# A change to a kernel

A Trainium2 kernel in raw Bass. Each change is traced through the code before it is run; then its result is given, and at the end why.

## The inputs

From the reference program:

~~~python
kernel_name = 'mk_flamingo_gated_d1_seqx_r8_7cd998'
~~~

The reference program's inputs, by name, type and shape:

~~~text
x: float32 [32, 56, 128]
ctx_1024: float32 [32, 1500, 128]
g_xattn: float32 [1]
g_ffn: float32 [1]
L0_xattn_qkv_w: float32 [384, 128]
L0_xattn_qkv_b: float32 [384]
L0_xattn_sa_out_w: float32 [128, 128]
L0_xattn_sa_out_b: float32 [128]
L0_xattn_in_proj_w: float32 [384, 128]
L0_xattn_in_proj_b: float32 [384]
L0_xattn_mha_out_w: float32 [128, 128]
L0_xattn_mha_out_b: float32 [128]
L0_xattn_lin1_w: float32 [512, 128]
L0_xattn_lin1_b: float32 [512]
L0_xattn_lin2_w: float32 [128, 512]
L0_xattn_lin2_b: float32 [128]
L0_xattn_ln1_g: float32 [128]
L0_xattn_ln1_b: float32 [128]
L0_xattn_ln2_g: float32 [128]
L0_xattn_ln2_b: float32 [128]
L0_xattn_ln3_g: float32 [128]
L0_xattn_ln3_b: float32 [128]
L0_ffn_router_w: float32 [4, 128, 4]
L0_ffn_router_b: float32 [4, 4]
L0_ffn_ln_g: float32 [4, 4, 128]
L0_ffn_ln_b: float32 [4, 4, 128]
L0_ffn_w1: float32 [4, 4, 128, 512]
L0_ffn_b1: float32 [4, 4, 512]
L0_ffn_w2: float32 [4, 4, 512, 128]
L0_ffn_b2: float32 [4, 4, 128]
~~~

## The kernel

This version passes the check below. Parts that the changes do not touch are left out, as marked.

~~~python
import concourse.bass as bass
from concourse import mybir
from contextlib import ExitStack
B, NQ, NKEY, C = 32, 56, 1500, 128
HEADS, HD = 8, 16
FF = 512
LAYERS, EXPERTS = 4, 4
TOK = B * NQ
P = 128
TP = PAIR = 2 * NQ
TILES = TOK // TP
KT, KP = 12, 125
QW = HEADS * NQ
NCH = 4
TPS = KT // NCH
SW = TPS * KP
RW = NKEY // TPS
CB = 8
CW = CB * NQ
CHUNKS = TOK // CW
CT = CW // TP
FT = FF // P
MS = 64.0
IS = 1024.0
COLUMNS = 8 + FT + LAYERS * EXPERTS
ROWS = 3 * P + LAYERS * EXPERTS + 2
EPS = 1e-5
WS = 64.0
def flamingo_block(nc, x, ctx_n, ctx_t, squares, columns, per_head, rows, dense, moe_columns, w1, w2, b2, out):
    f32, f16 = mybir.dt.float32, mybir.dt.float16
    ALU, ACT, AX = mybir.AluOpType, mybir.ActivationFunctionType, mybir.AxisListType
    add, sub, mul = ALU.add, ALU.subtract, ALU.mult
    es = ExitStack()
    with es:
        def sb(name, shape, dt=f32):
            return es.enter_context(nc.sbuf_tensor(name, shape, dt))
        def sem(name):
            return es.enter_context(nc.semaphore(name))
# ... lines 39 to 61 left out
        b1_s = moe_columns_s[:, 2 * LAYERS * EXPERTS:].rearrange("p (l k) -> p l k", l=LAYERS)
        rw_hi = sb("rw_hi", [P, LAYERS * EXPERTS], f16)
        rw_lo = sb("rw_lo", [P, LAYERS * EXPERTS], f16)
        rw_sum = sb("rw_sum", [P, LAYERS, EXPERTS])
        m_sa = sb("m_sa", [P, P])
        a_qk = sb("a_qk", [P, HEADS, P])
        a_vo = sb("a_vo", [P, HEADS, P])
        q_bias = sb("q_bias", [P, HEADS])
        x_tm = sb("x_tm", [P, TILES, P])
        y_tm = sb("y_tm", [P, TILES, P])
        z_tm = sb("z_tm", [P, TILES, P])
        f_t = sb("f_t", [P, TOK])
        stats = sb("stats", [P, CT, 6])
        mv = sb("mv", [P, CT, 2])
        ln_var, ln_neg, ln_scale, ln_shift = (sb(n, [P, 3, TILES]) for n in ("ln_var", "ln_neg", "ln_scale", "ln_shift"))
        q_region = sb("q_region", [P, B * QW])
        q_parts = q_region[:, :].bitcast(f16).rearrange("p (b s w) -> p b s w", b=B, s=2)
        ctx_sum = q_region[:, :].rearrange("p (b h n) -> p b h n", b=B, h=HEADS)
        n32 = [v[:].rearrange("p t c -> p (t c)")[:, 0:KT * P] for v in (y_tm, z_tm)]
        t32 = [sb(f"t32_{i}", [P, NKEY]) for i in range(2)]
        n_hi = [sb(f"n_hi{i}", [P, KT, P], f16) for i in range(2)]
        n_lo = [sb(f"n_lo{i}", [P, KT, P], f16) for i in range(2)]
        TPAD = NKEY + 4
        t_hi = [sb(f"t_hi{i}", [P, TPAD], f16) for i in range(2)]
        t_lo = [sb(f"t_lo{i}", [P, TPAD], f16) for i in range(2)]
        p32 = [sb(f"p32_{i}", [P, TPS, QW]) for i in range(2)]
        p_hi = [sb(f"p_hi{i}", [P, TPS, QW], f16) for i in range(2)]
        p_lo = [sb(f"p_lo{i}", [P, TPS, QW], f16) for i in range(2)]
        nmax = sb("nmax", [P, NCH])
        shift_d = [sb(f"shift_d{i}", [P, QW], f16) for i in range(2)]
        p_sum = [sb(f"p_sum{i}", [P, QW]) for i in range(2)]
        inv_sum = sb("inv_sum", [P, NCH])
        inv_parts = sb("inv_parts", [P, 2, NCH], f16)
        inv_diag = sb("inv_diag", [P, 2, QW], f16)
        w1_raw = sb("w1_raw", [P, EXPERTS, FF])
        w2_raw = sb("w2_raw", [P, EXPERTS * FT, P])
        def part(buf, words, dt=f32):
            v = buf[:].rearrange("p a b -> p (a b)") if len(buf.shape) == 3 else buf[:]
            v = v[:, 0:words] if v.dtype is f32 else v[:, 0:2 * words].bitcast(f32)
            return v if dt is f32 else v.bitcast(dt)
        def region(chunk, words, dt=f32, at=0):
            v = q_region[:, chunk * CB * QW + at:chunk * CB * QW + at + words]
            return v if dt is f32 else v.bitcast(dt)
        EW, HW = EXPERTS * FF // 2, FT * CW
        ffh = [region(c, HW).rearrange("p (q n) -> p q n", q=FT) for c in range(CHUNKS)]
        xt_hi, xt_lo = region(0, TOK // 2, f16, HW), region(0, TOK // 2, f16, HW + TOK // 2)
        h32 = [region(1 + i, HW, at=HW).rearrange("p (q n) -> p q n", q=FT) for i in range(2)]
        h_hi = [region(0, HW // 2, f16, i * HW // 2).rearrange("p (q n) -> p q n", q=FT) for i in range(2)]
        h_lo = [region(1, HW // 2, f16, i * HW // 2).rearrange("p (q n) -> p q n", q=FT) for i in range(2)]
        w1_hi = [part(p32[0], EW, f16), region(2, EW, f16)]
        w1_lo = [part(p32[1], EW, f16), region(3, EW, f16)]
        w2_hi = [part(t32[0], EW, f16), region(3, EW, f16, EW)]
        w2_lo = [part(t32[1], EW, f16), region(3, EW, f16, 2 * EW)]
        y_grp, z_grp = (part(p_hi[i], CT * P).rearrange("p (t c) -> p t c", t=CT) for i in (1, 0))
        b2_raw = [part(v, EXPERTS * P) for v in (n_lo[0], n_lo[1], t_lo[0], t_lo[1])]
        b2_parts = [part(v, EXPERTS * P, f16)[:, k * EXPERTS * P:(k + 1) * EXPERTS * P] for v in n_hi for k in range(2)]
        b1_fold = [sb(f"b1_fold{i}", [P, EXPERTS * FT]) for i in range(2)]
        te = [TP, CT, EXPERTS]
        pairs = [TP, CT, EXPERTS, EXPERTS]
        e_stats_s = sb("e_stats_s", [P, CT, 6])
        (m_sum, m_diff, v_sum, e_neg, e_mean, e_var, e_scale, e_shift, gap) = (
            sb(n, [P, CT]) for n in ("m_sum", "m_diff", "v_sum", "e_neg", "e_mean", "e_var", "e_scale", "e_shift", "gap"))
        lg, rank, best, second, picked, halves = (
            sb(n, [P, CT, EXPERTS]) for n in ("lg", "rank", "best", "second", "picked", "halves"))
        e_stds, lg_biases = sb("e_stds", [P, 2, CT]), sb("lg_biases", [P, 2, CT, EXPERTS])
        larger, equal = sb("larger", [P, CT, EXPERTS, EXPERTS]), sb("equal", [P, CT, EXPERTS, EXPERTS])
        lower = sb("lower", [P, EXPERTS, EXPERTS])
        comb_s = sb("comb_s", [P, CHUNKS, CT, EXPERTS])
        psum = es.enter_context(nc.psum_tensor("psum", [P, 8, 512], f32))
        bank = [psum[:, i, :] for i in range(8)]
        max_scores = psum[0:PAIR, 0:TPS, 0:RW]
        x_loaded = [sem(f"x_loaded{c}") for c in range(CHUNKS)]
        fold_loaded, w_loaded, moe_loaded = (sem(n) for n in ("fold_loaded", "w_loaded", "moe_loaded"))
        t_loaded = [sem(f"t_loaded{i}") for i in range(2)]
        n_loaded = [sem(f"n_loaded{i}") for i in range(2)]
        w1_loaded, w2_loaded = sem("w1_loaded"), sem("w2_loaded")
        consts_made, pool_step = sem("consts_made"), sem("pool_step")
        vec_step = sem("vec_step")
        heads_folded = sem("heads_folded")
        folds_mm, folds_done, gates_done, rows_gated = (sem(n) for n in ("folds_mm", "folds_done", "gates_done", "rows_gated"))
        var_ready, scale_ready, normed = ([sem(f"{n}{k}") for k in range(5)] for n in ("var_ready", "scale_ready", "normed"))
        y_tr, y_tr_evac, sa_mm, sa_added, z_tr, z_tr_evac = (sem(n) for n in ("y_tr", "y_tr_evac", "sa_mm", "sa_added", "z_tr", "z_tr_evac"))
        q_mm, q_hi_done, q_lo_done = sem("q_mm"), sem("q_hi_done"), sem("q_lo_done")
        max_mm, max_read, shift_ready = sem("max_mm"), sem("max_read"), sem("shift_ready")
        score_mm, phi_done, plo_done, p_added = sem("score_mm"), sem("phi_done"), sem("plo_done"), sem("p_added")
        pv_mm, ctx_copied, p_sum_mm, inv_ready, inv_diag_ready = (sem(n) for n in ("pv_mm", "ctx_copied", "p_sum_mm", "inv_ready", "inv_diag_ready"))
        inv_mm, sum_done = sem("inv_mm"), sem("sum_done")
        thi_done, tlo_done, nhi_done, nlo_done = sem("thi_done"), sem("tlo_done"), sem("nhi_done"), sem("nlo_done")
        x_biased = sem("x_biased")
        ca_mm, ca_added, ca_back, x2_tr, x2_tr_evac = (sem(n) for n in ("ca_mm", "ca_added", "ca_back", "x2_tr", "x2_tr_evac"))
        ff_back = sem("ff_back")
        ff1_mm, ff1_act, ff2_mm, ff2_added = sem("ff1_mm"), sem("ff1_act"), sem("ff2_mm"), sem("ff2_added")
        w_split, b1_mm, b1_done = sem("w_split"), sem("b1_mm"), sem("b1_done")
        b2_cleared, b2_loaded, b2_ready = sem("b2_cleared"), sem("b2_loaded"), sem("b2_ready")
        hid_mm, gelu_done, hhi_done, hlo_done = sem("hid_mm"), sem("gelu_done"), sem("hhi_done"), sem("hlo_done")
        y_mm, acc_done, y_saved = sem("y_mm"), sem("acc_done"), sem("y_saved")
        e_stats, e_normed, e_step, route_step = (sem(n) for n in ("e_stats", "e_normed", "e_step", "route_step"))
        xt_mm, xthi_done, xtlo_done, logit_mm = (sem(n) for n in ("xt_mm", "xthi_done", "xtlo_done", "logit_mm"))
        lg_ready, gap_ready, gate_tanh, comb_ready = (sem(n) for n in ("lg_ready", "gap_ready", "gate_tanh", "comb_ready"))
        out_ready, out_stored = sem("out_ready"), sem("out_stored")
        fold_loads = [(per_head_s[:], per_head), (squares_s[:], squares), (columns_s[:], columns),
                      (rows_s[:], rows.to_broadcast([P, ROWS]))]
        LN_IN, LN_ONE, LN_TWO, LN_THREE, LN_OUTER = range(5)
        LN_SLOT = (0, 1, 0, 1, 2)
        BR = 32
        def chunk(c):
            return slice(CT * c, CT * (c + 1)) if is_int(c) else bass.ds(c * CT, CT)
        def tiles_of(bank_i):
            return bank[bank_i][0:TP, :].rearrange("p (t c) -> p t c", t=CT)
        def last_count(l, g, e):
            return g * EXPERTS + (CHUNKS * EXPERTS * l + e)
        def expert_groups(engine, body):
            for l in range(LAYERS):
                peeled = 2 if l == LAYERS - 1 else 1
                for g in range(peeled):
                    body(l, g)
                with engine.Fori(peeled, CHUNKS) as g:
                    body(l, g)
        def chained(engine, s, base):
            done = [0]
            def link(ins):
                done[0] += 1
                ins.then_inc(s, 1)
                engine.wait_ge(s, base + done[0])
            return link
        def router_terms(m):
            slot = m % 2 if is_int(m) and m < CHUNKS else 0
            return e_stds[0:TP, slot, :], lg_biases[0:TP, slot, :, :]
        def follower(l, g):
            if is_int(g, 0):
                return CHUNKS * l + CHUNKS - 1, l, CHUNKS - 1
            if l == LAYERS - 1:
                return None
            return g + (CHUNKS * (l + 1) - 1), l + 1, g - 1
        block = es.enter_context(nc.Block())
        def seq_pairs(engine, step):
            step(0, 0)
            step(1, 1)
            with engine.Fori(1, B // 2 - 1) as i:
                for par in range(2):
                    step(i * 2 + par, par)
            step(B - 2, 0)
            step(B - 1, 1)
        def is_int(b, v=None):
            return type(b) is int and (v is None or b == v)
        def before(b, par, j):
            return (b, par, j - 1) if j else (b - 1, 1 - par, NCH - 1)
        ADDS = KT - 1
        def adds(b, j):
            return b * ADDS + (TPS * (j + 1) - 1)
        def context_sums(b):
            return ctx_sum[:, b, :, :] if is_int(b) else ctx_sum[:, bass.ds(b, 1), :, :].rearrange("p o h n -> p (o h) n")
        @block.sync
        def _(sp):
# ... lines 216 to 220 left out
            def load_t(b, par):
                if not is_int(b) or b >= 2:
                    sp.wait_ge(tlo_done, (b - 1) * NCH)
                sp.dma_start(t32[par][:], ctx_t[b] if is_int(b) else ctx_t[bass.ds(b, 1), :, :].rearrange("o p n -> (o p) n")).then_inc(t_loaded[par], 16)
            def load_n(b, par):
                if not is_int(b) or b >= 2:
                    sp.wait_ge(nlo_done, b - 1)
                else:
                    sp.wait_ge(z_tr, CHUNKS)
                sp.dma_start(n32[par][0:KP, :], ctx_n[b] if is_int(b) else ctx_n[bass.ds(b, 1), :, :].rearrange("o p n -> (o p) n")).then_inc(n_loaded[par], 16)
# ... lines 231 to 255 left out
        def _(pool):
            steps = [0]
            def step(ins):
                steps[0] += 1
                ins.then_inc(pool_step, 1)
                pool.wait_ge(pool_step, steps[0])
# ... lines 262 to 272 left out
            for i in range(2):
                nc.gpsimd.memset(t_hi[i][:, NKEY:TPAD], 0.0).then_inc(consts_made, 1)
                nc.gpsimd.memset(t_lo[i][:, NKEY:TPAD], 0.0).then_inc(consts_made, 1)
            T = nc.gpsimd.tensor_tensor
            def scale(k, c):
                at = LN_SLOT[k], slice(CT * c, CT * (c + 1))
                pool.wait_ge(var_ready[k], c + 1)
                step(T(ln_scale[0:TP, *at], ln_var[0:TP, *at], neghalf[0:TP, :], ALU.pow))
                T(ln_shift[0:TP, *at], ln_neg[0:TP, *at], ln_scale[0:TP, *at], mul).then_inc(scale_ready[k], 1)
# ... lines 282 to 288 left out
            def split_piece(l, k):
                s, e = l % 2, k % EXPERTS
                first = k < EXPERTS
                raw = w1_raw[:, e, :] if first else w2_raw[:, e * FT:(e + 1) * FT, :].rearrange("p q c -> p (q c)")
                hi, lo = (w1_hi[s], w1_lo[s]) if first else (w2_hi[s], w2_lo[s])
                cols = slice(e * FF, (e + 1) * FF)
                gain = moe_g_s[:, EXPERTS * l + e:EXPERTS * l + e + 1] if first else 1.0
                nc.gpsimd.tensor_scalar(hi[:, cols], raw, gain, WS, mul, mul)
                step(nc.gpsimd.tensor_scalar(raw, raw, gain, WS, mul, mul))
                last = nc.gpsimd.tensor_tensor(lo[:, cols], raw, hi[:, cols], sub)
                last.then_inc(w_split, 1)
            def split_share(l, g):
                for k in (2 * g, 2 * g + 1):
                    split_piece(l, k)
            def split_ready(l):
                if l == 0:
                    pool.wait_ge(moe_loaded, 16)
                pool.wait_ge(w1_loaded, 16 * (l + 1))
                pool.wait_ge(w2_loaded, 16 * (l + 1))
                pool.wait_ge(b1_mm, l + 1)
                if l == 0:
                    pool.wait_ge(tlo_done, B * NCH)
                elif l == 1:
                    pool.wait_ge(ff2_mm, CHUNKS)
                else:
                    pool.wait_ge(y_mm, CHUNKS * EXPERTS * (l - 1))
            def split_n(b, par):
                pool.wait_ge(nhi_done, b + 1)
                nc.gpsimd.tensor_tensor(n_lo[par][0:KP, :, :].rearrange("p t c -> p (t c)"), n32[par][0:KP, :],
                                        n_hi[par][0:KP, :, :].rearrange("p t c -> p (t c)"), sub).then_inc(nlo_done, 1)
            def sequence(b, par):
                total = p_sum[par][0:KP, :]
                for j in range(NCH):
                    for i in range(TPS):
                        t = TPS * j + i
                        if t == 0:
                            continue
                        pool.wait_ge(phi_done, b * KT + (t + 1))
                        tile = p32[j % 2][0:KP, i, :]
                        if t == 1:
                            if not (is_int(b) and b < 2):
                                pool.wait_ge(p_sum_mm, b - 1)
                            nc.gpsimd.tensor_tensor(total, p32[0][0:KP, 0, :], tile, add).then_inc(p_added, 1)
                        else:
                            pool.wait_ge(p_added, b * ADDS + (t - 1))
                            nc.gpsimd.tensor_tensor(total, total, tile, add).then_inc(p_added, 1)
                    if j == 1 and not is_int(b, B - 1):
                        split_n(b + 1, 1 - par)
                    if is_int(b, B - 1):
                        if j == 0:
                            split_ready(0)
                        for k in ((0,), (1,), (), (2, 3))[j]:
                            split_piece(0, EXPERTS + k)
# ... lines 342 to 346 left out
            TS = nc.gpsimd.tensor_scalar
            E_LINKS = 6
# ... lines 349 to 374 left out
            PIECES = ((0, 1), (2,), (3,), (), ())
# ... lines 376 to 387 left out
            def group(l, g):
                f = follower(l, g)
                if f is None:
                    return
                if l == 0 and g == 0:
                    normalise_e(f[0], f[1], lambda i: y_tm[0:TP, CT * f[2] + i, :])
# ... lines 394 to 406 left out
        def _(act):
            for dst, src in fold_loads:
                act.dma_start(dst, src).then_inc(fold_loaded, 16)
            def normalise(k, c, src, dst):
                act.wait_ge(scale_ready[k], c + 1)
                for i in range(CT):
                    t = CT * c + i
                    last = nc.scalar.activation(dst[0:TP, t, :], src(t, i), ACT.Identity, bias=ln_shift[0:TP, LN_SLOT[k], t:t + 1],
                                                scale=ln_scale[0:TP, LN_SLOT[k], t:t + 1])
                last.then_inc(normed[k], 1)
            def gained(c, bank_i, gain, s):
                a = {} if gain is None else {"scale": gain[:, 0:1], "bias": gain[:, 1:2]}
                nc.scalar.activation(f_t[:, c * CW:(c + 1) * CW], bank[bank_i][:, 0:CW], ACT.Identity, **a).then_inc(s, 1)
            def high_queries(c, h0, h1):
                for h in range(h0, h1):
                    k = c * HEADS + h
                    act.wait_ge(q_mm, k + 1)
                    nc.scalar.activation(q_parts[:, c * CB:(c + 1) * CB, 0, h * NQ:(h + 1) * NQ],
                                         bank[4 + k % 4][:, 0:CW].rearrange("p (b n) -> p b n", b=CB), ACT.Identity,
                                         bias=q_bias[:, h:h + 1]).then_inc(q_hi_done, 1)
            def split_t(b, par, j):
                if j == 0:
                    act.wait_ge(t_loaded[par], 16 * (b // 2 + 1) if is_int(b) else (b - par) * 8 + 16)
                nc.scalar.copy(t_hi[par][:, j * SW:(j + 1) * SW], t32[par][:, j * SW:(j + 1) * SW]).then_inc(thi_done, 1)
            def copy_sums(b):
                act.wait_ge(pv_mm, b * NCH + NCH)
                nc.scalar.copy(context_sums(b), bank[6][:, 0:QW].rearrange("p (h n) -> p h n", h=HEADS)).then_inc(ctx_copied, 1)
            def split_n(b, par):
                act.wait_ge(n_loaded[par], 16 * (b // 2 + 1) if is_int(b) else (b - par) * 8 + 16)
                nc.scalar.copy(n_hi[par][0:KP, :, :].rearrange("p t c -> p (t c)"), n32[par][0:KP, :]).then_inc(nhi_done, 1)
# ... lines 437 to 441 left out
            def heads_out(k, dst, first_bank, factor):
                act.wait_ge(folds_mm, k + 1)
                for i in range(2):
                    last = nc.scalar.activation(dst[:, 4 * i:4 * i + 4, :], bank[first_bank + i][:, :].rearrange("p (h c) -> p h c", h=4),
                                                ACT.Copy, scale=factor)
                last.then_inc(heads_folded, 1)
# ... lines 448 to 469 left out
            def sequence(b, par):
                for j in range(NCH):
                    ring = j % 2
                    if j == 1 and not is_int(b, 0):
                        copy_sums(b - 1)
                    if not (is_int(b, 0) and j < 2):
                        act.wait_ge(pv_mm, b * NCH + (j - 1))
                        act.wait_ge(p_added, adds(b, j - 2) if j >= 2 else adds(b - 1, j + 2))
                    for i in range(TPS):
                        t = TPS * j + i
                        act.wait_ge(score_mm, b * KT + (t + 1))
                        nc.scalar.activation(p32[ring][0:KP, i, :], bank[3 + i][0:KP, 0:QW], ACT.Exp)
                        nc.scalar.activation(p_hi[ring][0:KP, i, :], bank[3 + i][0:KP, 0:QW], ACT.Exp).then_inc(phi_done, 1)
                    if not (is_int(b) and b >= B - 2):
                        split_t(b + 2, par, j)
                    if j == 1 and not is_int(b, B - 1):
                        split_n(b + 1, 1 - par)
            seq_pairs(act, sequence)
            copy_sums(B - 1)
            def split_xt(m, g):
                act.wait_ge(xt_mm, m + 1)
                nc.scalar.copy(xt_hi[:, bass.ds(g * CW, CW)], bank[6][:, 0:CW]).then_inc(xthi_done, 1)
            def gate(m):
                act.wait_ge(gap_ready, m + 1)
                nc.scalar.activation(gap[0:TP], gap[0:TP], ACT.Tanh, scale=0.5).then_inc(gate_tanh, 1)
            def bank_tiles(i_bank):
                return lambda t, i: bank[i_bank][0:TP, i * P:(i + 1) * P]
            for s in range(CHUNKS + 1):
                if s >= 1:
# ... lines 499 to 530 left out
                    act.wait_ge(y_mm, u - 1)
                nc.scalar.copy(h_hi[par], h32[par]).then_inc(hhi_done, 1)
            def group(l, g):
                f = follower(l, g)
                start = l == 0 and is_int(g, 0)
                for e in range(EXPERTS):
                    if e == 3 and f is not None and not start:
                        split_xt(f[0], f[2])
                    unit(l, g, e)
                    if start:
                        if e == 0:
                            normalise(LN_THREE, CHUNKS - 1, bank_tiles(5), z_tm)
                            gate(CHUNKS - 3)
                        if e == 1:
                            split_xt(CHUNKS - 2, CHUNKS - 2)
                            normalise(LN_OUTER, CHUNKS - 1, lambda t, i: x_tm[0:TP, t, :], y_tm)
                        if e == 2:
                            gate(CHUNKS - 2)
                        if e == 3:
                            split_xt(f[0], f[2])
                    if e == 3 and f is not None:
                        gate(f[0])
            expert_groups(act, group)
        @block.vector
        def _(dve):
            steps = [0]
            def step(ins):
                steps[0] += 1
                ins.then_inc(vec_step, 1)
                dve.wait_ge(vec_step, steps[0])
            V = nc.vector
            def variances(k, c, src):
                for i in range(CT):
                    last = V.bn_stats(stats[0:TP, i, :], src(CT * c + i, i))
                step(last)
                for i in range(CT):
                    last = V.bn_aggr(mv[0:TP, i, :], stats[0:TP, i, :])
                step(last)
                at = LN_SLOT[k], slice(CT * c, CT * (c + 1))
                V.tensor_scalar(ln_neg[0:TP, *at], mv[0:TP, :, 0], -1.0, None, mul)
                V.tensor_scalar(ln_var[0:TP, *at], mv[0:TP, :, 1], EPS, None, add).then_inc(var_ready[k], 1)
            for c in range(CHUNKS):
                dve.wait_ge(x_loaded[c], 16)
                variances(LN_IN, c, lambda t, i: x_tm[0:TP, t, :])
            dve.wait_ge(fold_loaded, 16 * len(fold_loads))
            dve.wait_ge(folds_mm, 1)
            V.tensor_tensor(sa_bias, bank[3][:, 128:256], sa_bias, add)
            V.tensor_copy(m_sa[:], bank[3][:, 0:128]).then_inc(folds_done, 1)
            V.tensor_tensor(ca_bias, bank[3][:, 256:257], ca_bias, add)
            V.tensor_copy(rw_sum[:].rearrange("p l e -> p (l e)"), bank[3][:, 260:276])
            V.tensor_scalar(q_bias[:], bank[3][:, 280:288], HD ** -0.5, None, mul)
            step(V.tensor_scalar(rw_s, rw_s, WS, None, mul))
            step(V.tensor_copy(rw_hi[:], rw_s))
            V.tensor_tensor(rw_lo[:], rw_s, rw_hi[:], sub).then_inc(folds_done, 1)
            dve.wait_ge(folds_done, 2)
            def low_queries(c, h0, h1):
                for h in range(h0, h1):
                    k = c * HEADS + h
                    dve.wait_ge(q_hi_done, k + 1)
                    V.scalar_tensor_tensor(out=q_parts[:, c * CB:(c + 1) * CB, 1, h * NQ:(h + 1) * NQ],
                                           in0=bank[4 + k % 4][:, 0:CW].rearrange("p (b n) -> p b n", b=CB), scalar=q_bias[:, h:h + 1],
                                           in1=q_parts[:, c * CB:(c + 1) * CB, 0, h * NQ:(h + 1) * NQ],
                                           op0=add, op1=sub).then_inc(q_lo_done, 1)
            def split_t(b, par, j):
                dve.wait_ge(thi_done, b * NCH + (j + 1))
                V.tensor_tensor(t_lo[par][:, j * SW:(j + 1) * SW], t32[par][:, j * SW:(j + 1) * SW],
                                t_hi[par][:, j * SW:(j + 1) * SW], sub).then_inc(tlo_done, 1)
            def maximum(b, par, j):
                dve.wait_ge(max_mm, b * NCH + (j + 1))
                V.tensor_reduce(out=nmax[0:PAIR, j:j + 1],
                                in_=max_scores, axis=AX.XY, op=ALU.max).then_inc(max_read, 1)
                dve.wait_ge(max_read, b * NCH + (j + 1))
                if j == 0 and not (is_int(b) and b < 2):
                    dve.wait_ge(score_mm, (b - 1) * KT)
                V.tensor_scalar(shift_d[par][0:PAIR, j * PAIR:(j + 1) * PAIR], ident_h[0:PAIR, 0:PAIR],
                                nmax[0:PAIR, j:j + 1], -1.0 / MS, mul, mul).then_inc(shift_ready, 1)
            def fold_b1(l, bank_i):
                dve.wait_ge(b1_mm, l + 1)
                V.tensor_tensor(b1_fold[l % 2][:], bank[bank_i][:, 256:256 + EXPERTS * FT], b1_s[:, l, :], add).then_inc(b1_done, 1)
            dve.wait_ge(consts_made, 8)
            for s in range(CHUNKS + 2):
                if s < CHUNKS:
                    dve.wait_ge(normed[LN_IN], s + 1)
                    step(V.tensor_tensor(z_tm[0:TP, chunk(s), :], y_tm[0:TP, chunk(s), :],
                                         sa_bias[0:TP, None, :].to_broadcast([TP, CT, P]), add))
                if s >= 2:
                    low_queries(s - 2, 0, HEADS // 2)
                if s < CHUNKS:
                    dve.wait_ge(sa_mm, s + 1)
                    V.tensor_tensor(z_tm[0:TP, chunk(s), :], tiles_of(1), z_tm[0:TP, chunk(s), :], add).then_inc(sa_added, 1)
                    dve.wait_ge(sa_added, s + 1)
                if s == CHUNKS + 1:
                    maximum(0, 0, 0)
                if s >= 2:
                    low_queries(s - 2, HEADS // 2, HEADS)
                if s == CHUNKS + 1:
                    maximum(0, 0, 1)
                if s < CHUNKS:
                    variances(LN_ONE, s, lambda t, i: z_tm[0:TP, t, :])
                if s < 2:
                    for j in range(NCH):
                        split_t(s, s, j)
                if s == 1:
                    dve.wait_ge(gates_done, 1)
                    V.tensor_scalar(g3_row, g3_row, gates[:, 0:1], None, mul)
                    V.tensor_scalar(b3_row, b3_row, gates[:, 0:1], None, mul).then_inc(rows_gated, 1)
            def low_probs(b, j):
                ring = j % 2
                dve.wait_ge(phi_done, b * KT + TPS * (j + 1))
                V.tensor_tensor(p_lo[ring][0:KP, :, :].rearrange("p t w -> p (t w)"),
                                p32[ring][0:KP, :, :].rearrange("p t w -> p (t w)"),
                                p_hi[ring][0:KP, :, :].rearrange("p t w -> p (t w)"), sub).then_inc(plo_done, 1)
            def invert(b):
                dve.wait_ge(p_sum_mm, b + 1)
                link = chained(dve, inv_ready, b * 4)
                link(V.reciprocal(inv_sum[0:PAIR, :], bank[7][0:PAIR, QW:QW + NCH]))
                link(V.tensor_scalar(inv_sum[0:PAIR, :], inv_sum[0:PAIR, :], IS, None, mul))
                link(V.tensor_scalar(inv_parts[0:PAIR, 0, :], inv_sum[0:PAIR, :], 1.0, None, mul))
                link(V.tensor_tensor(inv_parts[0:PAIR, 1, :], inv_sum[0:PAIR, :], inv_parts[0:PAIR, 0, :], sub))
                blocks = [PAIR, 2 * NCH, PAIR]
                V.tensor_tensor(inv_diag[0:PAIR, :, :].rearrange("p s (j w) -> p (s j) w", j=NCH),
                                ident_h[0:PAIR, None, 0:PAIR].to_broadcast(blocks),
                                inv_parts[0:PAIR, :, :].rearrange("p s j -> p (s j)")[:, :, None].to_broadcast(blocks),
                                mul).then_inc(inv_diag_ready, 1)
            def divide(b):
                dve.wait_ge(inv_mm, b + 1)
                dve.wait_ge(ctx_copied, b + 1)
                o = context_sums(b)
                V.scalar_tensor_tensor(out=o, in0=bank[7][:, 0:QW].rearrange("p (h n) -> p h n", h=HEADS), scalar=1.0 / IS, in1=o,
                                       op0=mul, op1=mul).then_inc(sum_done, 1)
            maximum(0, 0, 2)
            fold_b1(0, 3)
            maximum(0, 0, 3)
            def sequence(b, par):
                for j in range(NCH):
                    first = is_int(b, 0) and j == 0
                    pb, ppar, pj = before(b, par, j)
                    if not first:
                        low_probs(pb, pj)
                    if not is_int(b, B - 1):
                        maximum(b + 1, 1 - par, j)
                    if not first and not (is_int(pb) and pb >= B - 2):
                        split_t(pb + 2, ppar, pj)
                    if not is_int(b, 0):
                        if j == 1:
                            invert(b - 1)
                        if j == 3:
                            divide(b - 1)
            seq_pairs(dve, sequence)
            low_probs(B - 1, NCH - 1)
            invert(B - 1)
            divide(B - 1)
            def to_residual(c, bank_i, bias, s):
                V.scalar_tensor_tensor(out=f_t[:, c * CW:(c + 1) * CW], in0=bank[bank_i][:, 0:CW], scalar=bias[:, 0:1],
                                       in1=f_t[:, c * CW:(c + 1) * CW], op0=add, op1=add).then_inc(s, 1)
            def bank_tiles(i_bank):
                return lambda t, i: bank[i_bank][0:TP, i * P:(i + 1) * P]
            def outer_residual(c):
                dve.wait_ge(normed[LN_THREE], c + 1)
                z, xc = z_tm[0:TP, chunk(c), :], x_tm[0:TP, chunk(c), :]
                step(V.tensor_tensor(z, z, g3_row[0:TP, None, :].to_broadcast([TP, CT, P]), mul))
                if c == 0:
                    dve.wait_ge(x_biased, 1)
                step(V.tensor_tensor(xc, xc, z, add))
                variances(LN_OUTER, c, lambda t, i: x_tm[0:TP, t, :])
            def e_statistics(m, src):
                if not is_int(m, 0):
                    dve.wait_ge(e_normed, m)
                for i in range(CT):
                    last = V.bn_stats(e_stats_s[0:TP, i, :], src(i))
                last.then_inc(e_stats, 1)
            def split_xt(m, g):
                dve.wait_ge(xthi_done, m + 1)
                V.tensor_tensor(xt_lo[:, bass.ds(g * CW, CW)], bank[6][:, 0:CW], xt_hi[:, bass.ds(g * CW, CW)], sub).then_inc(xtlo_done, 1)
            RANK_LINKS, WEIGH_LINKS = 9, 2
            a = slice(0, TP)
            def rank_experts(m):
                link = chained(dve, route_step, m * (RANK_LINKS + WEIGH_LINKS))
                e_std, lg_bias = router_terms(m)
                dve.wait_ge(logit_mm, m + 1)
                link(V.scalar_tensor_tensor(out=lg[a], in0=bank[7][a, 0:CT * EXPERTS].rearrange("p (t e) -> p t e", t=CT),
                                            scalar=1.0 / WS, in1=e_std[:, :, None].to_broadcast(te), op0=mul, op1=mul))
                last = V.tensor_tensor(lg[a], lg[a], lg_bias, add)
                last.then_inc(lg_ready, 1)
                dve.wait_ge(lg_ready, m + 1)
                other, own = lg[a, :, None, :].to_broadcast(pairs), lg[a, :, :, None].to_broadcast(pairs)
                V.tensor_tensor(larger[a], other, own, ALU.is_gt)
                link(V.tensor_tensor(equal[a], other, own, ALU.is_equal))
                link(V.tensor_tensor(equal[a], equal[a], lower[a, None, :, :].to_broadcast(pairs), mul))
                link(V.tensor_tensor(larger[a], larger[a], equal[a], add))
                link(V.tensor_reduce(out=rank[a], in_=larger[a], axis=AX.X, op=add))
                V.tensor_scalar(best[a], rank[a], 0.0, None, ALU.is_equal)
                link(V.tensor_scalar(second[a], rank[a], 1.0, None, ALU.is_equal))
                V.tensor_tensor(picked[a], best[a], second[a], add)
                link(V.tensor_tensor(best[a], best[a], second[a], sub))
                link(V.tensor_tensor(halves[a], best[a], lg[a], mul))
                link(V.tensor_tensor(halves[a, :, 0:2], halves[a, :, 0:2], halves[a, :, 2:4], add))
                V.tensor_tensor(gap[a], halves[a, :, 0], halves[a, :, 1], add).then_inc(gap_ready, 1)
            def weigh_experts(m, g):
                link = chained(dve, route_step, m * (RANK_LINKS + WEIGH_LINKS) + RANK_LINKS)
                dve.wait_ge(gate_tanh, m + 1)
                link(V.tensor_tensor(best[a], best[a], gap[a, :, None].to_broadcast(te), mul))
                link(V.tensor_tensor(best[a], best[a], picked[a], add))
                d = comb_s[a, g, :, :] if is_int(g) else comb_s[a, bass.ds(g, 1), :, :].rearrange("p o t e -> p (o t) e")
                V.tensor_scalar(d, best[a], 0.5 / WS, None, mul).then_inc(comb_ready, 1)
            def output_bias(l):
                if l == 0:
                    dve.wait_ge(b2_loaded, 16 * 2 * LAYERS)
                rows = slice(0, BR + 1)
                step(V.tensor_scalar(b2_raw[l][rows, :], b2_raw[l][rows, :], WS, None, mul))
                step(V.tensor_copy(b2_parts[l][rows, :], b2_raw[l][rows, :]))
                V.tensor_tensor(b2_parts[l][BR:BR + 1, :], b2_raw[l][BR:BR + 1, :], b2_parts[l][BR:BR + 1, :], sub).then_inc(b2_ready, 1)
            def dense_residual(c):
                dve.wait_ge(ff2_mm, c + 1)
                to_residual(c, 2, l2b_s, ff2_added)
                dve.wait_ge(ff_back, c + 1)
                variances(LN_THREE, c, bank_tiles(5))
# ... lines 748 to 771 left out
            def low_parts(l, g, e):
                u, par = last_count(l, g, e), e % 2
                dve.wait_ge(hhi_done, u + 1)
                V.tensor_tensor(h_lo[par], h32[par], h_hi[par], sub).then_inc(hlo_done, 1)
# ... lines 776 to 794 left out
            def finish(g):
                V.scalar_tensor_tensor(out=x_tm[0:TP, chunk(g), :], in0=y_grp[0:TP],
                                       scalar=gates[0:TP, 1:2], in1=x_tm[0:TP, chunk(g), :], op0=mul, op1=add).then_inc(out_ready, 1)
            def group(l, g):
                f = follower(l, g)
                start = l == 0 and is_int(g, 0)
                for e in range(EXPERTS):
                    if is_int(g, 0) and 0 < l < LAYERS - 1 and e == 3:
                        fold_b1(l + 1, 7)
                    if start and e == 2:
                        rank_experts(CHUNKS - 2)
                    if e == 3 and f is not None and not start:
                        rank_experts(f[0])
                    low_parts(l, g, e)
                    if start and e == 0:
                        outer_residual(CHUNKS - 1)
                        weigh_experts(CHUNKS - 3, CHUNKS - 3)
                    if start and e == 1:
                        split_xt(CHUNKS - 2, CHUNKS - 2)
                    if e == 2 and f is not None and not start or e == 3 and start:
                        split_xt(f[0], f[2])
                    if e:
                        accumulate(l, g, e - 1)
                    elif not start:
                        accumulate(l - 1 if is_int(g, 0) else l, CHUNKS - 1 if is_int(g, 0) else g - 1, EXPERTS - 1)
                        if f is None:
                            finish(g - 1)
                        else:
                            e_statistics(f[0], lambda i: y_grp[0:TP, i, :])
                    if start and e == 1:
                        fold_b1(1, 7)
                        dve.wait_ge(normed[LN_OUTER], CHUNKS)
                        e_statistics(CHUNKS - 1, lambda i: y_tm[0:TP, CT * (CHUNKS - 1) + i, :])
                    if start and e == 2:
                        weigh_experts(CHUNKS - 2, CHUNKS - 2)
                    if start and e == 3:
                        rank_experts(f[0])
                    if e == 3 and f is not None:
                        weigh_experts(f[0], f[2])
            expert_groups(dve, group)
            accumulate(LAYERS - 1, CHUNKS - 1, EXPERTS - 1)
            finish(CHUNKS - 1)
        @block.tensor
        def _(pe):
            def mm(dst, lhs, rhs, start=True, stop=True):
                return nc.tensor.matmul(dst, lhs, rhs, start=start, stop=stop)
            pe.wait_ge(fold_loaded, 16 * len(fold_loads))
            pe.wait_ge(consts_made, 8)
            mm(bank[3][:, 0:128], sa_wv_s, sa_wot_s)
            mm(bank[3][:, 128:256], sa_bv_s[:, 0:1].to_broadcast([P, P]), sa_wot_s)
            mm(bank[3][:, 256:257], wot_s, bv_s[:])
            mm(bank[3][:, 260:276], ones32[:], rw_s)
            for h in range(HEADS):
                last = mm(bank[3][:, 280 + h:281 + h], wk_s[:, h, :], bq_s[:, h:h + 1])
            last.then_inc(folds_mm, 1)
            def fold_heads(first_bank, a, b):
                for h in range(HEADS):
                    last = mm(bank[first_bank + h // 4][:, (h % 4) * P:(h % 4 + 1) * P], a[:, h, :], b[:, h, :])
                last.then_inc(folds_mm, 1)
            def to_features(c, src, bank_i, s):
                for i in range(CT):
                    last = nc.tensor.transpose(bank[bank_i][:, i * TP:(i + 1) * TP], src[0:TP, CT * c + i, :], ident[0:TP, 0:TP])
                last.then_inc(s, 1)
            def to_tokens(c, bank_i, s):
                for i in range(CT):
                    t = CT * c + i
                    last = nc.tensor.transpose(bank[bank_i][0:TP, i * P:(i + 1) * P], f_t[:, t * TP:(t + 1) * TP], ident[:])
                last.then_inc(s, 1)
            def fold_queries(c, h0, h1):
                for h in range(h0, h1):
                    k = c * HEADS + h
                    if k >= 4:
                        pe.wait_ge(q_lo_done, k - 3)
                    mm(bank[4 + k % 4][:, 0:CW], a_qk[:, h, :], f_t[:, c * CW:(c + 1) * CW]).then_inc(q_mm, 1)
            def queries(b, s, w0, w):
                if is_int(b):
                    return q_parts[:, b, s, w0:w0 + w]
                return q_parts[:, bass.ds(b, 1), s, w0:w0 + w].rearrange("p o w -> p (o w)")
            def maximum(b, par, j):
                if j == 0:
                    pe.wait_ge(thi_done, (b + 1) * NCH)
                if not (is_int(b, 0) and j == 0):
                    pe.wait_ge(max_read, b * NCH + j)
                for r in range(TPS):
                    last = mm(psum[0:PAIR, r, 0:RW], queries(b, 0, j * PAIR, PAIR), t_hi[par][:, r * RW:(r + 1) * RW])
                last.then_inc(max_mm, 1)
            def fold_b1(l, bank_i, k0=0, k1=EXPERTS * FT):
                if k0 == 0:
                    pe.wait_ge(w1_loaded, 16 * (l + 1))
                    if l == 0:
                        pe.wait_ge(moe_loaded, 16)
                for k in range(k0, k1):
                    e, q = divmod(k, FT)
                    last = mm(bank[bank_i][:, 256 + k:257 + k], w1_raw[:, e, q * P:(q + 1) * P],
                              moe_b_s[:, EXPERTS * l + e:EXPERTS * l + e + 1])
                if k1 == EXPERTS * FT:
                    last.then_inc(b1_mm, 1)
            for s in range(CHUNKS + 2):
                if s < CHUNKS:
                    pe.wait_ge(normed[LN_IN], s + 1)
                    if s:
                        pe.wait_ge(y_tr_evac, s)
                    to_features(s, y_tm, 0, y_tr)
                if s == 0:
                    fold_heads(4, wq_s, wk_s)
                    pe.wait_ge(folds_done, 1)
                if s == 1:
                    fold_heads(6, wv_s, wo_s)
                if s >= 2:
                    if s == 2:
                        pe.wait_ge(heads_folded, 2)
                    pe.wait_ge(z_tr_evac, s - 1)
                    fold_queries(s - 2, 0, HEADS // 2)
                if s < CHUNKS:
                    pe.wait_ge(y_tr_evac, s + 1)
                    if s:
                        pe.wait_ge(sa_added, s)
                    for i in range(CT):
                        t = CT * s + i
                        last = mm(bank[1][0:TP, i * P:(i + 1) * P], f_t[:, t * TP:(t + 1) * TP], m_sa[:])
                    last.then_inc(sa_mm, 1)
                if s == CHUNKS + 1:
                    pe.wait_ge(z_tr_evac, CHUNKS)
                    maximum(0, 0, 0)
                if s >= 2:
                    fold_queries(s - 2, HEADS // 2, HEADS)
                if s == CHUNKS + 1:
                    maximum(0, 0, 1)
                if 1 <= s <= CHUNKS:
                    pe.wait_ge(normed[LN_ONE], s)
                    if s > 1:
                        pe.wait_ge(z_tr_evac, s - 1)
                    to_features(s - 1, z_tm, 2, z_tr)
            maximum(0, 0, 2)
            fold_b1(0, 3)
            maximum(0, 0, 3)
            pe.wait_ge(q_lo_done, CHUNKS * HEADS)
            pe.wait_ge(b1_done, 1)
            def scores(b, par, j):
                if j == 0:
                    pe.wait_ge(tlo_done, (b + 1) * NCH)
                    pe.wait_ge(shift_ready, (b + 1) * NCH)
                for i in range(TPS):
                    t = TPS * j + i
                    dst = bank[3 + i][:, 0:QW]
                    keys = slice(t * KP, t * KP + P)
                    if not (is_int(b, 0) and j == 0):
                        pe.wait_ge(phi_done, b * KT + (t - TPS + 1))
                    mm(dst, t_hi[par][:, keys], queries(b, 0, 0, QW), True, False)
                    mm(dst, t_hi[par][:, keys], queries(b, 1, 0, QW), False, False)
                    mm(dst, t_lo[par][:, keys], queries(b, 0, 0, QW), False, False)
                    mm(dst, scale_h[0:PAIR, :], shift_d[par][0:PAIR, :], False, True).then_inc(score_mm, 1)
            def weighted(b, par, j):
                ring = j % 2
                pe.wait_ge(plo_done, b * NCH + (j + 1))
                if j == 0:
                    pe.wait_ge(nlo_done, b + 1)
                    if not is_int(b, 0):
                        pe.wait_ge(ctx_copied, b)
                for i in range(TPS):
                    t = TPS * j + i
                    hi, lo = p_hi[ring][0:KP, i, :], p_lo[ring][0:KP, i, :]
                    first, end = t == 0, t == KT - 1
                    mm(bank[6][:, 0:QW], n_hi[par][0:KP, t, :], hi, first, False)
                    mm(bank[6][:, 0:QW], n_hi[par][0:KP, t, :], lo, False, False)
                    last = mm(bank[6][:, 0:QW], n_lo[par][0:KP, t, :], hi, False, end)
                last.then_inc(pv_mm, 1)
            def probability_sums(b, par):
                pe.wait_ge(p_added, b * ADDS + ADDS)
                if not (is_int(b) and b < 1):
                    pe.wait_ge(sum_done, b)
                for j in range(NCH):
                    last = mm(bank[7][0:PAIR, QW + j:QW + j + 1], p_sum[par][0:KP, j * PAIR:(j + 1) * PAIR], ones32[0:KP, 0:1])
                last.then_inc(p_sum_mm, 1)
            def spread_inverses(b):
                pe.wait_ge(inv_diag_ready, b + 1)
                mm(bank[7][:, 0:QW], ones_w[0:PAIR, :], inv_diag[0:PAIR, 0, :], True, False)
                mm(bank[7][:, 0:QW], ones_w[0:PAIR, :], inv_diag[0:PAIR, 1, :], False, True).then_inc(inv_mm, 1)
            def sequence(b, par):
                for j in range(NCH):
                    if not is_int(b, B - 1):
                        maximum(b + 1, 1 - par, j)
                    if j == 2 and not is_int(b, 0):
                        spread_inverses(b - 1)
                    scores(b, par, j)
                    if not (is_int(b, 0) and j == 0):
                        weighted(*before(b, par, j))
                    if j == 0 and not is_int(b, 0):
                        probability_sums(b - 1, 1 - par)
            seq_pairs(pe, sequence)
            def project(c, h0, h1):
                if h0 == 0:
                    pe.wait_ge(sum_done, (c + 1) * CB)
                    if c:
                        pe.wait_ge(ca_added, c)
                for h in range(h0, h1):
                    last = mm(bank[0][:, 0:CW], a_vo[:, h, :], ctx_sum[:, c * CB:(c + 1) * CB, h, :], h == 0, h == HEADS - 1)
                if h1 == HEADS:
                    last.then_inc(ca_mm, 1)
            pe.wait_ge(max_read, B * NCH)
            project(0, 0, HEADS // 2)
            weighted(B - 1, 1, NCH - 1)
            probability_sums(B - 1, 1)
            project(0, HEADS // 2, HEADS)
            spread_inverses(B - 1)
            def transposes_e(m, g):
                pe.wait_ge(e_normed, m + 1)
                if not is_int(m, 0):
                    pe.wait_ge(xtlo_done, m)
                for i in range(CT):
                    last = nc.tensor.transpose(bank[6][:, i * TP:(i + 1) * TP], z_grp[0:TP, i, :], ident[0:TP, 0:TP])
                last.then_inc(xt_mm, 1)
            def logits(m, l, g):
                pe.wait_ge(xtlo_done, m + 1)
                if not is_int(m, 0):
                    pe.wait_ge(lg_ready, m)
                cols = slice(EXPERTS * l, EXPERTS * (l + 1))
                for i in range(CT):
                    dst = bank[7][0:TP, i * EXPERTS:(i + 1) * EXPERTS]
                    hi, lo = (v[:, bass.ds(g * CW + i * TP, TP)] for v in (xt_hi, xt_lo))
                    mm(dst, hi, rw_hi[:, cols], True, False)
                    mm(dst, hi, rw_lo[:, cols], False, False)
                    last = mm(dst, lo, rw_hi[:, cols], False, True)
                last.then_inc(logit_mm, 1)
# ... lines 1019 to 1054 left out
            def hidden(l, g, e):
                u, s = last_count(l, g, e), l % 2
                if is_int(g, 0):
                    pe.wait_ge(w_split, 2 * EXPERTS * l + (e + 1 if l else EXPERTS + e + 1))
                toks = bass.ds(g * CW, CW)
                for q in range(FT):
                    if not (is_int(u, 0)):
                        pe.wait_ge(gelu_done, u * FT + (q - FT + 1))
                    dst, w = bank[q][:, 0:CW], slice(e * FF + q * P, e * FF + (q + 1) * P)
                    mm(dst, w1_hi[s][:, w], xt_hi[:, toks], True, False)
                    mm(dst, w1_hi[s][:, w], xt_lo[:, toks], False, False)
                    mm(dst, w1_lo[s][:, w], xt_hi[:, toks], False, True).then_inc(hid_mm, 1)
# ... lines 1067 to 1083 left out
            def group(l, g):
                f = follower(l, g)
                start = l == 0 and is_int(g, 0)
                for e in range(EXPERTS):
# ... lines 1088 to 1110 left out
                    if is_int(g, 0) and l < LAYERS - 1 and e in B1_PARTS[l > 0]:
                        if e == 0:
                            pe.wait_ge(lg_ready, CHUNKS * l + CHUNKS - 1 if l else CHUNKS - 2)
                        fold_b1(l + 1, 7, *B1_PARTS[l > 0][e])
            expert_groups(pe, group)
            output(LAYERS - 1, CHUNKS - 1, EXPERTS - 1)
_OUT = (B, NQ, C)
def kernel(**inputs):
# ... lines 1119 to 1126 left out
    def heads_first(w):
        return w.reshape(HEADS, HD, P).transpose(1, 0, 2)
    layout = {
        "x": a["x"].reshape(TOK, C),
# ... lines 1131 to 1153 left out
    for name, v in layout.items():
        v = _np.ascontiguousarray(v)
        arrays[f"in_{name}"] = v
        args.append(nc.dram_tensor(f"in_{name}", v.shape, _mybir.dt.from_np(v.dtype), kind="ExternalInput").ap())
    args.append(nc.dram_tensor("out", (TOK, C), _mybir.dt.float32, kind="ExternalOutput").ap())
    flamingo_block(nc, *args)
    r = _run(nc, [arrays], core_ids=[0])
    return _np.asarray(r.results[0]["out"]).reshape(_OUT)
~~~

## The check

Each version is built for the chip and then run in the instruction-level simulator with its race detector on. The run must end, and the outputs must be finite and agree with the reference within bounds. A version can fail by a data race, a semaphore race, a deadlock, NaN or inf, wrong values, a read of memory that it has not written, or a refusal by the build. The simulator fills memory that was never written with NaN and refuses most reads of bytes that still belong to an earlier tile.

## Change 1, to the kernel above

~~~diff
--- before.py
+++ after.py
@@ -129,7 +129,9 @@
         comb_s = sb("comb_s", [P, CHUNKS, CT, EXPERTS])
         psum = es.enter_context(nc.psum_tensor("psum", [P, 8, 512], f32))
         bank = [psum[:, i, :] for i in range(8)]
-        max_scores = psum[0:PAIR, 0:TPS, 0:RW]
+        def max_scores(b, j):
+            k = TPS * (j % 2) if is_int(b, 0) else 0
+            return psum[0:PAIR, k:k + TPS, 0:RW]
         x_loaded = [sem(f"x_loaded{c}") for c in range(CHUNKS)]
         fold_loaded, w_loaded, moe_loaded = (sem(n) for n in ("fold_loaded", "w_loaded", "moe_loaded"))
         t_loaded = [sem(f"t_loaded{i}") for i in range(2)]
@@ -598,7 +600,7 @@
             def maximum(b, par, j):
                 dve.wait_ge(max_mm, b * NCH + (j + 1))
                 V.tensor_reduce(out=nmax[0:PAIR, j:j + 1],
-                                in_=max_scores, axis=AX.XY, op=ALU.max).then_inc(max_read, 1)
+                                in_=max_scores(b, j), axis=AX.XY, op=ALU.max).then_inc(max_read, 1)
                 dve.wait_ge(max_read, b * NCH + (j + 1))
                 if j == 0 and not (is_int(b) and b < 2):
                     dve.wait_ge(score_mm, (b - 1) * KT)
@@ -659,7 +661,7 @@
                 V.scalar_tensor_tensor(out=o, in0=bank[7][:, 0:QW].rearrange("p (h n) -> p h n", h=HEADS), scalar=1.0 / IS, in1=o,
                                        op0=mul, op1=mul).then_inc(sum_done, 1)
             maximum(0, 0, 2)
-            fold_b1(0, 3)
+            fold_b1(0, 6)
             maximum(0, 0, 3)
             def sequence(b, par):
                 for j in range(NCH):
@@ -873,10 +875,13 @@
             def maximum(b, par, j):
                 if j == 0:
                     pe.wait_ge(thi_done, (b + 1) * NCH)
-                if not (is_int(b, 0) and j == 0):
+                if is_int(b, 0):
+                    if j >= 2:
+                        pe.wait_ge(max_read, j - 1)
+                else:
                     pe.wait_ge(max_read, b * NCH + j)
                 for r in range(TPS):
-                    last = mm(psum[0:PAIR, r, 0:RW], queries(b, 0, j * PAIR, PAIR), t_hi[par][:, r * RW:(r + 1) * RW])
+                    last = mm(max_scores(b, j)[:, r, :], queries(b, 0, j * PAIR, PAIR), t_hi[par][:, r * RW:(r + 1) * RW])
                 last.then_inc(max_mm, 1)
             def fold_b1(l, bank_i, k0=0, k1=EXPERTS * FT):
                 if k0 == 0:
@@ -926,7 +931,7 @@
                         pe.wait_ge(z_tr_evac, s - 1)
                     to_features(s - 1, z_tm, 2, z_tr)
             maximum(0, 0, 2)
-            fold_b1(0, 3)
+            fold_b1(0, 6)
             maximum(0, 0, 3)
             pe.wait_ge(q_lo_done, CHUNKS * HEADS)
             pe.wait_ge(b1_done, 1)
~~~

### Trace

1. The diff, hunk by hunk.
   - `max_scores` becomes a function of (b, j). For b the integer 0 and j odd it covers PSUM banks 3, 4, 5, otherwise banks 0, 1, 2; partitions 0:112, columns 0:500.
   - DVE `maximum`: the reduce reads `max_scores(b, j)`. Touches `nmax`, `max_read`.
   - DVE `fold_b1(0, 6)`: the bias fold is read from bank 6 columns 256:272 instead of bank 3. Touches `b1_mm`, `b1_done`.
   - PE `maximum`: for b = 0, no `max_read` wait at j = 0 and 1, and `j - 1` at j = 2 and 3; other b unchanged. The destination is `max_scores(b, j)[:, r, :]`.
   - PE `fold_b1(0, 6)`: 16 one-column matmuls into bank 6.

2. Shapes and legality. TPS = 12/4 = 3 and RW = 1500/3 = 500, so one matmul writes 500 fp32, which is 2000 bytes of a 2 KiB bank. `max_scores(b, j)[:, r, :]` is [112, 500], the same form as the old destination. The VectorE reduce has one PSUM input over three banks, as before, only at a different base. k + TPS is at most 6 of 8 banks. The operands are closed by the slice `psum[0:PAIR, k:k + TPS, 0:RW]`.

3. Do both engines pick the same banks? PE and DVE both call `max_scores` with b = 0 as an integer in the prologue: j = 0 gives 0-2, j = 1 gives 3-5, j = 2 gives 0-2, j = 3 gives 3-5. In `sequence`, b + 1 is 1 or larger, or a loop expression, so k = 0 on both. They agree.

4. Increment counts. `max_mm` still rises once per call on PE and `max_read` once per call on DVE, so the steady wait `b * NCH + j` at b = 1, j = 0 asks for 4, met after the four prologue reductions. In the prologue j = 2 asks for 1 and j = 3 asks for 2. Each reduction k needs only `max_mm` >= k, and PE does not wait on a later reduction to produce it. No cycle appears in these waits.

5. Reuse among the maxima themselves. j = 2 writes banks 0-2 after `max_read` >= 1, the reader of j = 0. j = 3 writes banks 3-5 after `max_read` >= 2, the reader of j = 1. `maximum(1, 1, 0)` waits for 4 before banks 0-2, and it precedes `scores(0, 0, 0)` on PE, which reuses banks 3-5. So the j = 3 data has been read before the scores overwrite it.

6. Who else owns banks 3, 4, 5 when `maximum(0, 0, 1)` runs? On PE at s = CHUNKS + 1 = 5 the order is: `fold_queries(3, 0, 4)`, wait `z_tr_evac` 4, `maximum(0, 0, 0)`, `fold_queries(3, 4, 8)`, `maximum(0, 0, 1)`. In `fold_queries`, k = c * 8 + h and the destination is `bank[4 + k % 4][:, 0:CW]`. With c = 3 and h = 4..7, k = 28, 29, 30, 31, hence banks 4, 5, 6, 7.
   The readers are ACT `high_queries` (wait `q_mm` k + 1, read `bank[4 + k % 4]`) and DVE `low_queries` (wait `q_hi_done` k + 1, read the same bank, increment `q_lo_done`).

7. Does anything order the j = 1 matmuls after these readers? The r = 1 matmul writes bank 4, where k = 28 lies, and needs `q_lo_done` >= 29. The r = 2 matmul writes bank 5, where k = 29 lies, and needs 30.
   The last PE waits are `pe.wait_ge(q_lo_done, k - 3)`: 25 at k = 28, 26 at 29, 27 at 30, 28 at 31. The value 28 means that k = 27 is finished, nothing later. After the matmul for k = 31 comes `maximum(0, 0, 1)`, whose `thi_done` wait applies only at j = 0 and whose new branch waits only at `j >= 2`. No wait remains.

8. Could DVE's own progress make the order hold anyway? On DVE at s = 5 the order is `low_queries(3, 0, 4)` (k = 24..27), `maximum(0, 0, 0)`, `low_queries(3, 4, 8)` (k = 28..31), `maximum(0, 0, 1)`. PE's value 28 is reached before DVE starts its reduction of 1500 elements per partition. PE needs nothing more from DVE to issue k = 31 and the three new matmuls. DVE reads bank 4 for k = 28 only after that reduction. The PE writes are therefore unordered with that read and are likely to land first. ACT's read of bank 4 for k = 28 has no edge to the later PE write either.
   In the old code j = 1 wrote banks 0-2, disjoint from 4-7, so the missing `q_lo_done` wait was of no account. The Trainium skill's PSUM page says that a TensorE write and a ScalarE or VectorE access to one bank and quadrant at once is an error that the hardware does not arbitrate, and that guarding must be by bank and quadrant. The matmul covers partitions 0:112 and the readers all 128, so they share bytes as well.

9. Bank 3 at the j = 1 write. Its DVE fold readers precede all `low_queries` on DVE, and DVE waits `folds_done` 2; PE has since met `q_lo_done` 28. The printed readers of bank 3 are ordered. The left-out ACT lines may use bank 3, but no verdict rests on that.

10. `fold_b1(0, 6)` on PE. Bank 6 last held k = 30, columns 0:448, and the fold writes columns 256:272. `maximum(0, 0, 2)` before it waits for `max_read` >= 1, which DVE signals before `low_queries(3, 4, 8)`. The `w1_loaded` and `moe_loaded` waits concern input DMAs. So the fold is also unordered with the bank 6 readers of k = 30, which would need `q_lo_done` >= 31. The wait `pe.wait_ge(q_lo_done, CHUNKS * HEADS)` comes only after `maximum(0, 0, 3)`. This is a second unordered pair.

11. Later use of bank 6. `weighted(0, 0, 0)` writes it after PE's `pe.wait_ge(b1_done, 1)`, and DVE's fold reads columns 256:272 after `b1_mm` 1. That side is ordered. The j = 3 write to banks 4 and 5 follows `max_read` 2, which DVE signals after k = 31, so it is clean too.

12. Weighing. No hang was found, and the operands are legal. Overwritten projections would also make `q_parts` low halves wrong for sequences 24..31, but the unordered access itself comes earlier. The first fault expected is the `maximum(0, 0, 1)` write to banks 4 and 5 against the k = 28 and 29 reads. It is unordered on every schedule, with bank 6 behind it. The forecast is a data race report in PSUM.

Verdict before the run: it fails with a data race (chance of passing: 3 in 100).

### Result

The version failed with a data race.

~~~text
PsumBankConflict: PSUM bank conflict (core 0): PE WRITE(psum) and the earlier Activation READ(psum) both use PSUM bank 4, partitions 0-31, and nothing orders them: the earlier instruction is Activation instruction #86 and engine PE is only synchronized with Activation instructions through #85.
Prior Instruction I-1270 : ACT Activation wait:S[q_mm]>=29 out=[dt.float16@q_region_set+21728:[[28672, 128], [896, 8], [1, 56]]] in=[dt.float32@psum_set+2048:[[4096, 128], [1, 448]], dt.float32@q_bias_set+4:[[8, 128], [1, 1]], 1, 0] func=ActivationFunctionType.Identity  update:S[q_hi_done]++1
Current Instruction I-5101 :  PE Matmult out=[dt.float32@psum_set+2048:[[4096, 112], [1, 500]]] in=[dt.float16@t_hi0_set+500:[[1504, 128], [1, 500]], dt.float16@q_region_set+112:[[28672, 128], [1, 112]]] start_tensor_calc=True stop_tensor_calc=True tile_size=(128, 128) tile_position=(0, 0) 
~~~

## Trying a fix

Step 7 found this fault: Activation #86, the `q_mm` >= 29 read of bank 4, is k = 28, and PE knows it only through #85. Waiting for `q_lo_done` 32 before j = 1 covers banks 4 and 5, plus step 10's bank 6 fold.

~~~diff
--- before.py
+++ after.py
@@ -877,4 +877,6 @@
                     pe.wait_ge(thi_done, (b + 1) * NCH)
                 if is_int(b, 0):
+                    if j == 1:
+                        pe.wait_ge(q_lo_done, CHUNKS * HEADS)
                     if j >= 2:
                         pe.wait_ge(max_read, j - 1)
~~~

Each `q_lo_done` increment follows both reads of its query bank, so 32 frees banks 4 to 7 before `maximum(0, 0, 1)` and the later fold. PE has issued k = 31 and the j = 0 maxima by then, and DVE places all `low_queries` before its j = 1 reduction, so no cycle arises. Banks 3 to 5 pass to the scores after `max_read` 4. What remains is a left-out user of bank 3 or 6, a small risk. Chance of passing: 93 in 100.

The patched version passed the check.

The run confirms that a wait for 32 before `maximum(0, 0, 1)` removes the race, not how a chip behaves, as the patched version was not run on one. It cures the fault. For j = 1, 30 would do, and 31 before `fold_b1(0, 6)`; neither was run. DVE's order puts `max_read` 1 before 32, so j = 1 no longer overlaps the j = 0 reduction; j = 2 and 3 keep the alternation.

## Why change 1 failed

The rule is a skill page's and the message's: accesses of two engines to one bank and quadrant must be ordered. The Trainium skill's PSUM page says that the hardware does not arbitrate a collision and colliding reads mostly get wrong data. A PE write landing first would also replace the projection, so a chip is exposed too (not run). Before the change, j = 1 used banks 0 to 2, which no query projection uses.

The trace in hindsight. The forecast was right. Step 7 decided it: it put the last `q_lo_done` wait at 28 against the 29 needed for bank 4. Step 8's remark that ACT's k = 28 read has no edge to the later PE write is the exact pair reported.

The bank 5 pair (k = 29) of step 7 and the bank 6 pair of step 10, `fold_b1(0, 6)` against the k = 30 readers, were not reached by the failing run. The patched version has neither, since those writes now follow the wait for 32. Step 9 left the unprinted users of bank 3 open; the patched version's pass shows no conflict there with the added wait in place, and does not say whether one existed without it.

To carry over. When a change moves a matmul's output to other PSUM banks, list every access by another engine to the same banks and quadrants that may still be pending at that point of the PE stream. Check that the waits PE has met cover each of them, directly or through another engine. A ring wait such as `k - 3` leaves the final four entries uncovered until some later wait covers them.
